# Recurrence phase: key PSUM buffer goes from two halves of a bank to one buffer, with shifted issue slots

A Trainium2 kernel in raw Bass, reviewed for correctness before it was run.

## The reference

~~~python
import numpy as np
import jax
import jax.numpy as jnp
def _softmax(x, axis=-1):
    return jax.nn.softmax(x, axis=axis)
def _gelu(x):
    return jax.nn.gelu(x, approximate=True)
def _silu(x):
    return jax.nn.silu(x)
def _sigmoid(x):
    return jax.nn.sigmoid(x)
def _layernorm(x, axis=-1, eps=1e-05):
    m = jnp.mean(x, axis=axis, keepdims=True)
    v = jnp.var(x, axis=axis, keepdims=True)
    return (x - m) / jnp.sqrt(v + eps)
def _scatter_add(tgt, idx, src, axis=0):
    return tgt.at[idx].add(src)
def _segment_sum(src, seg, n):
    return jax.ops.segment_sum(src, seg, n)
kernel_name = 'mk_lm_tower_d1_tok_ids1024_r4_8096b7'
def setup_inputs(seed: int=0):
    np.random.seed(seed)
    _w = jnp.asarray
    def _rec_inputs():
        import jax
        import jax.numpy as jnp
        _rk = jax.random.key(seed)
        x = jax.random.randint(jax.random.fold_in(_rk, 1), (32, 128), 0, 64, jnp.int32)
        return x
    x = _rec_inputs()
    def _L0_tok_setup():
        import jax, jax.numpy as jnp
        import numpy as np
        B, S, E, C, H = (8, 256, 256, 64, 16)
        LN_EPS = 1e-05
        key = jax.random.key(seed)
        ks = jax.random.split(key, 12)
        sc = 0.02
        return {'input_seq': jax.random.randint(ks[0], (B, S), 0, C, dtype=jnp.int64), 'emb_W': jax.random.normal(ks[1], (E, C), jnp.float32) * sc, 'emb_b': jax.random.normal(ks[2], (E,), jnp.float32) * sc, 'Wq': jax.random.normal(ks[3], (E, E), jnp.float32) * sc, 'bq': jax.random.normal(ks[4], (E,), jnp.float32) * sc, 'Wk': jax.random.normal(ks[5], (E, E), jnp.float32) * sc, 'bk': jax.random.normal(ks[6], (E,), jnp.float32) * sc, 'Wv': jax.random.normal(ks[7], (E, E), jnp.float32) * sc, 'bv': jax.random.normal(ks[8], (E,), jnp.float32) * sc, 'Wo': jax.random.normal(ks[9], (E, E), jnp.float32) * sc, 'bo': jax.random.normal(ks[10], (E,), jnp.float32) * sc}
    _L0_tok_all = _L0_tok_setup()
    _L0_tok_in = {k: v for k, v in _L0_tok_all.items() if k in ('emb_W', 'emb_b', 'Wq', 'bq', 'Wk', 'bk', 'Wv', 'bv', 'Wo', 'bo')}
    del _L0_tok_all
    def _L0_attn_setup():
        import jax, jax.numpy as jnp
        import numpy as np
        B, S, HID, NH = (8, 1024, 256, 16)
        D = HID // NH
        LN_EPS = 1e-05
        def _l2norm(a):
            n = jnp.sqrt(jnp.sum(a * a, axis=-1, keepdims=True))
            return a / jnp.maximum(n, 1e-12)
        key = jax.random.key(seed)
        ks = jax.random.split(key, 8)
        s = 0.02
        x = jax.random.normal(ks[0], (B, S, HID), jnp.float32)
        Wq = jax.random.normal(ks[1], (HID, NH * D), jnp.float32) * s
        Wk = jax.random.normal(ks[2], (HID, NH * D), jnp.float32) * s
        Wv = jax.random.normal(ks[3], (HID, NH * D), jnp.float32) * s
        Wbeta = jax.random.normal(ks[4], (HID, NH), jnp.float32) * s
        Wg = jax.random.normal(ks[5], (HID, NH * D), jnp.float32) * s
        Wout = jax.random.normal(ks[6], (NH * D, HID), jnp.float32) * s
        ln_g = jnp.ones((NH * D,), jnp.float32)
        ln_b = jnp.zeros((NH * D,), jnp.float32)
        return {'x': x, 'Wq': Wq, 'Wk': Wk, 'Wv': Wv, 'Wbeta': Wbeta, 'Wg': Wg, 'Wout': Wout, 'ln_g': ln_g, 'ln_b': ln_b}
    _L0_attn_all = _L0_attn_setup()
    _L0_attn_in = {k: v for k, v in _L0_attn_all.items() if k in ('Wq', 'Wk', 'Wv', 'Wbeta', 'Wg', 'Wout', 'ln_g', 'ln_b')}
    del _L0_attn_all
    def _L0_ffn_setup():
        import jax, jax.numpy as jnp
        import numpy as np
        B, S, D, E, H, K = (64, 512, 256, 32, 1024, 8)
        key = jax.random.key(seed)
        k0, k1, k2, k3 = jax.random.split(key, 4)
        x = jax.random.normal(k0, (B, S, D), jnp.float32)
        gate_w = jax.random.normal(k1, (E, D), jnp.float32) * (1.0 / np.sqrt(D))
        gate_b = jnp.zeros((E,), jnp.float32)
        w1 = jax.random.normal(k2, (E, D + 1, H), jnp.float32) * (1.0 / np.sqrt(D + 1))
        w2 = jax.random.normal(k3, (E, H + 1, D), jnp.float32) * (1.0 / np.sqrt(H + 1))
        return {'x': x, 'gate_w': gate_w, 'gate_b': gate_b, 'w1': w1, 'w2': w2}
    _L0_ffn_all = _L0_ffn_setup()
    _L0_ffn_in = {k: v for k, v in _L0_ffn_all.items() if k in ('gate_w', 'gate_b', 'w1', 'w2')}
    del _L0_ffn_all
    return {'x': x, 'L0_tok_emb_W': _L0_tok_in['emb_W'], 'L0_tok_emb_b': _L0_tok_in['emb_b'], 'L0_tok_Wq': _L0_tok_in['Wq'], 'L0_tok_bq': _L0_tok_in['bq'], 'L0_tok_Wk': _L0_tok_in['Wk'], 'L0_tok_bk': _L0_tok_in['bk'], 'L0_tok_Wv': _L0_tok_in['Wv'], 'L0_tok_bv': _L0_tok_in['bv'], 'L0_tok_Wo': _L0_tok_in['Wo'], 'L0_tok_bo': _L0_tok_in['bo'], 'L0_attn_Wq': _L0_attn_in['Wq'], 'L0_attn_Wk': _L0_attn_in['Wk'], 'L0_attn_Wv': _L0_attn_in['Wv'], 'L0_attn_Wbeta': _L0_attn_in['Wbeta'], 'L0_attn_Wg': _L0_attn_in['Wg'], 'L0_attn_Wout': _L0_attn_in['Wout'], 'L0_attn_ln_g': _L0_attn_in['ln_g'], 'L0_attn_ln_b': _L0_attn_in['ln_b'], 'L0_ffn_gate_w': _L0_ffn_in['gate_w'], 'L0_ffn_gate_b': _L0_ffn_in['gate_b'], 'L0_ffn_w1': _L0_ffn_in['w1'], 'L0_ffn_w2': _L0_ffn_in['w2']}
def reference(x, L0_tok_emb_W, L0_tok_emb_b, L0_tok_Wq, L0_tok_bq, L0_tok_Wk, L0_tok_bk, L0_tok_Wv, L0_tok_bv, L0_tok_Wo, L0_tok_bo, L0_attn_Wq, L0_attn_Wk, L0_attn_Wv, L0_attn_Wbeta, L0_attn_Wg, L0_attn_Wout, L0_attn_ln_g, L0_attn_ln_b, L0_ffn_gate_w, L0_ffn_gate_b, L0_ffn_w1, L0_ffn_w2):
    import jax
    import jax.numpy as jnp
    def _L0_tok_ref(input_seq, emb_W, emb_b, Wq, bq, Wk, bk, Wv, bv, Wo, bo):
        import jax, jax.numpy as jnp
        import numpy as np
        B, S, E, C, H = (8, 256, 256, 64, 16)
        LN_EPS = 1e-05
        emb = emb_W.T[input_seq] + emb_b
        b, s, e = emb.shape
        d = e // H
        q = (emb @ Wq.T + bq).reshape(b, s, H, d)
        k = (emb @ Wk.T + bk).reshape(b, s, H, d)
        v = (emb @ Wv.T + bv).reshape(b, s, H, d)
        scores = jnp.einsum('bqhd,bkhd->bhqk', q, k) / jnp.sqrt(jnp.float32(d))
        probs = jax.nn.softmax(scores, axis=-1)
        ctx = jnp.einsum('bhqk,bkhd->bqhd', probs, v).reshape(b, s, e)
        attn_out = ctx @ Wo.T + bo
        y = attn_out + emb
        mu = jnp.mean(y, axis=(1, 2), keepdims=True)
        var = jnp.var(y, axis=(1, 2), keepdims=True)
        return (y - mu) / jnp.sqrt(var + LN_EPS)
    def _L0_attn_ref(x, Wq, Wk, Wv, Wbeta, Wg, Wout, ln_g, ln_b):
        import jax, jax.numpy as jnp
        import numpy as np
        B, S, HID, NH = (8, 1024, 256, 16)
        D = HID // NH
        LN_EPS = 1e-05
        def _l2norm(a):
            n = jnp.sqrt(jnp.sum(a * a, axis=-1, keepdims=True))
            return a / jnp.maximum(n, 1e-12)
        b, s, _ = x.shape
        nh = Wbeta.shape[1]
        d = Wq.shape[1] // nh
        q = _l2norm((x @ Wq).reshape(b, s, nh, d))
        k = _l2norm((x @ Wk).reshape(b, s, nh, d))
        v = (x @ Wv).reshape(b, s, nh, d)
        beta = jax.nn.sigmoid(x @ Wbeta)
        qT = jnp.moveaxis(q, 1, 0)
        kT = jnp.moveaxis(k, 1, 0)
        vT = jnp.moveaxis(v, 1, 0)
        bT = jnp.moveaxis(beta, 1, 0)
        state0 = jnp.zeros((b, nh, d, d), x.dtype)
        def step(state, inp):
            qt, kt, vt, bt = inp
            kk = kt[..., :, None] * kt[..., None, :]
            bb = bt[..., None, None]
            state = state * (1.0 - bb * kk) + bb * (vt[..., :, None] * kt[..., None, :])
            out_t = jnp.einsum('bhij,bhj->bhi', state, qt)
            return (state, out_t)
        _, outs = jax.lax.scan(step, state0, (qT, kT, vT, bT))
        out = jnp.moveaxis(outs, 0, 1).reshape(b, s, nh * d)
        mu = jnp.mean(out, axis=-1, keepdims=True)
        var = jnp.mean((out - mu) ** 2, axis=-1, keepdims=True)
        out = (out - mu) / jnp.sqrt(var + LN_EPS) * ln_g + ln_b
        out = out * jax.nn.silu(x @ Wg)
        return out @ Wout
    def _L0_ffn_ref(x, gate_w, gate_b, w1, w2):
        import jax, jax.numpy as jnp
        import numpy as np
        B, S, D, E, H, K = (64, 512, 256, 32, 1024, 8)
        b, s, d = x.shape
        logits = jnp.einsum('bsd,ed->bse', x, gate_w) + gate_b
        probs = jax.nn.softmax(logits, axis=-2)
        vals_t, idx_t = jax.lax.top_k(probs.transpose(0, 2, 1), K)
        vals = vals_t.transpose(0, 2, 1)
        idx = idx_t.transpose(0, 2, 1)
        flat_idx = idx.reshape(b, K * E)
        tok = jnp.take_along_axis(x, flat_idx[:, :, None], axis=1)
        tok = tok.reshape(b, K, E, d)
        merged = jnp.einsum('bked,bke->bed', tok, vals)
        ones = jnp.ones(merged.shape[:-1] + (1,), merged.dtype)
        h = jnp.einsum('bei,eih->beh', jnp.concatenate([merged, ones], -1), w1)
        h = jax.nn.gelu(h, approximate=False)
        o = jnp.einsum('bej,ejo->beo', jnp.concatenate([h, ones], -1), w2)
        out_tok = jnp.einsum('beo,bke->bkeo', o, vals).reshape(b, K * E, d)
        out = jnp.zeros_like(x).at[jnp.arange(b)[:, None], flat_idx].add(out_tok)
        return out
    h = _L0_tok_ref(x, L0_tok_emb_W, L0_tok_emb_b, L0_tok_Wq, L0_tok_bq, L0_tok_Wk, L0_tok_bk, L0_tok_Wv, L0_tok_bv, L0_tok_Wo, L0_tok_bo)
    h = h + _L0_attn_ref(_layernorm(h, axis=-1), L0_attn_Wq, L0_attn_Wk, L0_attn_Wv, L0_attn_Wbeta, L0_attn_Wg, L0_attn_Wout, L0_attn_ln_g, L0_attn_ln_b)
    h = h + _L0_ffn_ref(_layernorm(h, axis=-1), L0_ffn_gate_w, L0_ffn_gate_b, L0_ffn_w1, L0_ffn_w2)
    return h
_drawn_inputs = setup_inputs
def setup_inputs(seed=0):
    import zlib
    import numpy as np
    out = dict(_drawn_inputs(seed))
    spreads = {'L0_attn_ln_g': (1.0, 0.6), 'L0_attn_ln_b': (0.0, 0.8), 'L0_ffn_gate_b': (0.0, 2.0)}
    factors = {'L0_tok_Wq': 200.0,
     'L0_tok_bq': 200.0,
     'L0_tok_Wk': 200.0,
     'L0_tok_bk': 200.0,
     'L0_ffn_gate_w': 8.0,
     'L0_ffn_w1': 8.0,
     'L0_ffn_w2': 8.0}
    for name, (base, spread) in spreads.items():
        noise = np.random.default_rng([zlib.crc32(name.encode()), seed]).standard_normal(out[name].shape)
        drawn = base * np.exp(spread * noise) if base else spread * noise
        out[name] = jnp.asarray(drawn.astype(out[name].dtype))
    for name, factor in factors.items():
        out[name] = (out[name] * factor).astype(out[name].dtype)
    return out
~~~

## The kernel before

This version failed with a data race:

~~~text
PsumBankConflict: PSUM bank conflict (core 0): PE WRITE(ps_k) and the earlier DVE READ(ps_k) both use PSUM bank 7, partitions 0-31, and nothing orders them: the earlier instruction is DVE instruction #504 and engine PE is only synchronized with DVE instructions through #501. Two engines may not access one 2048-byte PSUM bank within the same 32-partition quadrant at the same time, reads included and whether or not their bytes overlap (here partitions 0-127 on DVE and 0-127 on PE): the bank is one single-ported RAM per partition and the hardware does not arbitrate. On trn2 the NEFF runs to completion and NRT reports TRAINIUM_NC_ERROR_TYPE_PSUM_COLLISION (NRT_EXEC_COMPLETED_WITH_ERR, code 1004), a colliding read can return corrupted data and a colliding Activation or DVE write is mostly dropped; measured for every pairing of a PE write, an Activation read or write and a DVE read or write in one block, clean across quadrants and across banks. Order the two with a semaphore wait, or put them on different banks. (neuron-cc's scheduler fences such pairs, in a pass concourse does not run; Tile serializes the accesses to each PSUM bank.)
Prior Instruction I-2073 : DVE TensorTensor out=[dt.float32@xtab1_set+1024:[[2048, 128], [1, 1024]]] in=[dt.float32@tab_set:R[DVE_tmp_2078][[16384, 128], [1, 8], [16, 8], [0, 16]], dt.float32@ps_k_set+128:[[512, 128], [0, 8], [1, 128]]] op=AluOpType.mult  update:S[rt_dve]++1
[cut]
~~~

Parts that the change does not touch are left out, as marked.

~~~python
import concourse.bass as bass
from concourse import mybir
from contextlib import ExitStack
F32 = mybir.dt.float32
I32 = mybir.dt.int32
ALU = mybir.AluOpType
ACT = mybir.ActivationFunctionType
AX = mybir.AxisListType
P = 128
B, T = 32, 128
E, C = 256, 64
H, D = 16, 16
X, HID, TOPK = 32, 1024, 8
KT = E // P
PAIRS = B // 2
HP = H // 2
GB = P // H
QB = P // X
QUADS = B // QB
NPROJ = 4 * E + H
HT = HID // P
EPS = 1e-5
BIG = 1e30
START = 16
class Chain:
    def __init__(self, eng, sem):
        self.eng, self.sem, self.base, self.k, self.i, self.per, self.first = eng, sem, 0, 0, None, 0, 0
    def value(self):
        if self.i is None:
            return self.base + self.k
        return self.i * self.per + (self.base + self.k - self.first * self.per)
    def link(self, ins):
        self.k += 1
        ins.then_inc(self.sem, 1)
        self.eng.wait_ge(self.sem, self.value())
    def enter(self, i, per, first=0):
        self.base, self.k, self.i, self.per, self.first = self.base + self.k, 0, i, per, first
    def leave(self, end):
        assert self.k == self.per, (self.k, self.per)
        self.base, self.k, self.i = self.base + (end - self.first) * self.per, 0, None
def tower(nc, a, out):
    with ExitStack() as life:
        sems = {}
        fresh = []
        def sem(name):
            assert name not in sems, name
            sems[name] = life.enter_context(nc.semaphore(name))
            if "chain" not in name:
                fresh.append(sems[name])
            return sems[name]
        def sb(ctx, name, shape, dt=F32, side=None):
            return ctx.enter_context(nc.sbuf_tensor(name, shape, dt, **({"side": side} if side else {})))
        def pb(ctx, name, width):
            return ctx.enter_context(nc.psum_tensor(name, [P, width], F32))
# ... lines 55 to 59 left out
        m["rec_out"] = nc.dram_tensor("rec_out", [B, E, T], F32, kind="Internal").ap()
        m["exp_out"] = nc.dram_tensor("exp_out", [B, X, E], F32, kind="Internal").ap()
        m["ident"] = sb(life, "ident", [P, P])
        m["mhalf"] = sb(life, "mhalf", [P, PAIRS])
        for name, shape in (("w_out", [P, KT, E]), ("lng", [P, E]), ("lnb", [P, E]), ("gw", [X, E]), ("gb", [P, 1])):
# ... lines 65 to 80 left out
        with ExitStack() as mid:
            recurrence(nc, a, m, sem, lambda n, s, d=F32: sb(mid, n, s, d), lambda n, w: pb(mid, n, w))
        held.close()
        for name, shape in (("h2", [P, B, E]), ("picked", [P, QUADS, T]), ("merged", [P, KT, X, B]),
# ... lines 85 to 116 left out
def token_attention(nc, a, m, sem, sb):
    ident, onehot, h_tab = m["ident"], m["onehot"], m["h_tab"]
    emb_w = sb("emb_w", [P, KT, C])
    emb_bc = sb("emb_bc", [P, KT])
# ... lines 121 to 141 left out
    with ExitStack() as ctx:
        ps = [ctx.enter_context(nc.psum_tensor(f"s_ps{i}", [P, 512], F32)) for i in range(8)]
# ... lines 144 to 178 left out
        def _(pool):
            pch = Chain(pool, sem("p_chain0"))
            pch.link(nc.gpsimd.memset(ident[:], 0.0))
            pch.link(nc.gpsimd.affine_select(out=ident[:], in_=ident[:], compare_op=ALU.not_equal, fill=1.0,
                                             base=0, pattern=[[-1, P]], channel_multiplier=1))
            for s in range(2):
# ... lines 185 to 199 left out
            for s in range(2):
                pch.link(nc.gpsimd.memset(same_half[s * C:(s + 1) * C, s * C:(s + 1) * C], 1.0))
            nc.gpsimd.tensor_tensor(ident64[:], ident[:, 0:C], ident[:, C:P], ALU.add).then_inc(masks, 1)
        @block.vector
        def _(dve):
# ... lines 205 to 242 left out
        def _(pe):
            pe.wait_ge(masks, START + 1)
            for n in range(4):
                pe.wait_ge(ld_w, START + 16 * 4)
                for ki in range(KT):
                    for ko in range(KT):
                        last = nc.tensor.transpose(ps[n][:, ki * E + ko * P:ki * E + (ko + 1) * P],
                                                   w_nat[:, n, ko, ki * P:(ki + 1) * P], ident[:])
                last.then_inc(w_tp, 1)
            pe.wait_ge(emb_ok, START + 1)
# ... lines 253 to 265 left out
            for k in range(KT):
                last = nc.tensor.transpose(ps[5][:, E + k * P:E + (k + 1) * P], emb_t[:, k], ident[:])
            last.then_inc(e_tp, 1)
            pe.wait_ge(q_ok, START + 1)
# ... lines 270 to 278 left out
    with ExitStack() as ctx:
        def sbx(n, s):
            return ctx.enter_context(nc.sbuf_tensor(n, s, F32))
# ... lines 282 to 290 left out
        ps_t = [ctx.enter_context(nc.psum_tensor(f"ps_t{i}", [P, HP * P], F32)) for i in range(2)]
        ps_c = [ctx.enter_context(nc.psum_tensor(f"ps_c{i}", [P, 512], F32)) for i in range(2)]
        ps_y = [ctx.enter_context(nc.psum_tensor(f"ps_y{i}", [P, 512], F32)) for i in range(2)]
# ... lines 294 to 299 left out
        TURNS = PAIRS // 2
# ... lines 301 to 386 left out
        def _(pe):
            def transpose_prob(i, s):
                pe.wait_ge(ex_ok[s], START + i + 1)
                pe.wait_ge(pt_ok[s], START + i)
                for g in range(HP):
                    last = nc.tensor.transpose(ps_t[s][:, g * P:(g + 1) * P], prob[s][:, g * P:(g + 1) * P], ident[:])
                last.then_inc(pt_mm[s], 1)
            def context(i, s):
# ... lines 395 to 401 left out
            def transpose_context(i, s):
                pe.wait_ge(cx_ok[s], START + i + 1)
                pe.wait_ge(y_ok[s], START + i)
                for k in range(KT):
                    last = nc.tensor.transpose(ps_y[s][:, k * P:(k + 1) * P], cx[s][:, k * P:(k + 1) * P], ident[:])
                last.then_inc(ct_mm[s], 1)
            def project(i, s):
# ... lines 409 to 428 left out
UN = 8
UNITS = PAIRS * UN
TV = 2 * PAIRS
HB = E // KT // D
IB = 4
UT = 2 * IB * T
def recurrent_inputs(nc, a, m, sem, sb):
    ident, h_tab, g_tab = m["ident"], m["h_tab"], m["g_tab"]
    cnt, stats6, same_half, tab = m["cnt"], m["stats6"], m["same_half"], m["tab"]
    w_all = sb("w_all", [P, KT, NPROJ])
# ... lines 439 to 449 left out
    with ExitStack() as ctx:
        ps = ctx.enter_context(nc.psum_tensor("st_ps", [P, 2, 512], F32))
# ... lines 452 to 486 left out
    with ExitStack() as ctx:
        def sbx(n, s):
            return ctx.enter_context(nc.sbuf_tensor(n, s, F32))
# ... lines 490 to 498 left out
        ps_x = [ctx.enter_context(nc.psum_tensor(f"ps_x{i}", [P, 512], F32)) for i in range(2)]
        ps_qk = ctx.enter_context(nc.psum_tensor("ps_qk", [P, 2 * E], F32))
        ps_vg = ctx.enter_context(nc.psum_tensor("ps_vg", [P, 2 * E], F32))
# ... lines 502 to 507 left out
        TURNS = PAIRS // 2
# ... lines 509 to 531 left out
                ch.link(nc.vector.tensor_tensor(
                    tab[:, bass.ds(r, 1), 0:2].rearrange("p o j (h d) -> p (o j h) d", d=D),
                    raw[s][:].rearrange("p (h d) -> p h d", d=D),
                    rnorm[s][:].unsqueeze(2).broadcast_to([P, 2 * H, D]), ALU.mult))
                nc.vector.tensor_tensor(tab[:, bass.ds(r, 1), 2].rearrange("p o (h d) -> p (o h) d", d=D),
                                        tab[:, bass.ds(r, 1), 1].rearrange("p o (h d) -> p (o h) d", d=D),
                                        beta[s][:].unsqueeze(2).broadcast_to([P, H, D]), ALU.mult).then_inc(tb_ok[s], 1)
            def step(t, new=True, old=True):
                for s in range(2):
                    if new:
                        rows(t, s, 2 * t + s)
                for s in range(2):
                    if old:
                        values(t - 1, s, 2 * (t - 1) + s)
                        norms(t - 1, s)
                        table(t - 1, s, 2 * (t - 1) + s)
            step(0, old=False)
            with nc.vector.Fori(1, TURNS) as t:
                ch.enter(t, 2 * (1 + 13 + 1), 1)
                step(t)
            ch.leave(TURNS)
            step(TURNS, new=False)
        @block.scalar
        def _(act):
            def copy_rows(i, s):
                act.wait_ge(xt_mm[s], START + i + 1)
                act.wait_ge(pj_mm[s], START + i)
                nc.scalar.copy(x1_t[s][:].rearrange("p k c -> p (k c)"), ps_x[s][:, 0:E]).then_inc(xt_ok[s], 1)
            def squares(i, s):
                act.wait_ge(pj_mm[s], START + i + 1)
                act.wait_ge(tb_ok[s], START + i)
                nc.scalar.activation(beta[s][:], ps_x[s][:, E:E + H], ACT.Sigmoid)
                nc.scalar.activation(sig[s][:], ps_vg[:, E:], ACT.Sigmoid).then_inc(sg_ok[s], 1)
                nc.scalar.copy(raw[s][:], ps_qk[:])
                nc.scalar.square(sq[s][:], ps_qk[:].rearrange("p (h d) -> p h d", d=D)).then_inc(sq_ok[s], 1)
            def step(t, new=True, old=True):
                for s in range(2):
                    if old:
                        squares(t - 1, s)
                    if new:
                        copy_rows(t, s)
            step(0, old=False)
            with nc.scalar.Fori(1, TURNS) as t:
                step(t)
            step(TURNS, new=False)
        @block.tensor
        def _(pe):
            def transpose_rows(i, s):
                pe.wait_ge(x_ok[s], START + i + 1)
                pe.wait_ge(sg_ok[s], START + i)
                for k in range(KT):
                    last = nc.tensor.transpose(ps_x[s][:, k * P:(k + 1) * P], x1[s][:, k * P:(k + 1) * P], ident[:])
                last.then_inc(xt_mm[s], 1)
            def project(i, s):
                pe.wait_ge(xt_ok[s], START + i + 1)
                pe.wait_ge(sq_ok[1 - s], START + i + s)
                pe.wait_ge(vg_free[1 - s], START + i + s)
                for dst, lo, n in ((ps_qk[:], 0, 2 * E), (ps_vg[:], 2 * E, 2 * E), (ps_x[s][:, E:E + H], 4 * E, H)):
                    for k in range(KT):
                        last = nc.tensor.matmul(dst, x1_t[s][:, k], w_all[:, k, lo:lo + n],
                                                start=k == 0, stop=k == KT - 1)
                last.then_inc(pj_mm[s], 1)
            def step(t, new=True, old=True):
                for s in range(2):
                    if old:
                        project(t - 1, s)
                    if new:
                        transpose_rows(t, s)
            step(0, old=False)
            with nc.tensor.Fori(1, TURNS) as t:
                step(t)
            step(TURNS, new=False)
        @block.sync
        def _(sp):
            m["start"](sp)
class Unit:
    def __init__(self, i, n):
        while n >= 2 * UN:
            i, n = i + 1, n - 2 * UN
        while n < 0:
            i, n = i - 1, n + 2 * UN
        self.i, self.n = i, n
        self.u = 2 * UN * i + n
        self.pair, self.s = 2 * i + n // UN, n // UN
        self.v = 4 * i + n // 4
        self.k, self.block = n // 4 % 2, n % 4
        self.first = n % UN == 0
def recurrence(nc, a, m, sem, sb, pb):
    ident, onehot, tab, sel, rec_out = m["ident"], m["onehot"], m["tab"], m["sel"], m["rec_out"]
    xtab = [sb(f"xtab{i}", [P, D, P]) for i in range(2)]
    utab = [sb(f"utab{i}", [P, D, P]) for i in range(2)]
    hot = [sb(f"hot{i}", [P, T]) for i in range(2)]
    q_st = [sb(f"q_st{i}", [P, E]) for i in range(2)]
    q_pos = [sb(f"q_pos{i}", [P, 2, KT, T]) for i in range(2)]
    fac = [sb(f"fac{i}", [P, UT]) for i in range(2)]
    state = [sb(f"state{i}", [P, UT]) for i in range(4)]
    read = [sb(f"read{i}", [P, 2, IB, T]) for i in range(2)]
    osb = [sb(f"osb{i}", [P, 2, T]) for i in range(2)]
    ps_x = pb("ps_xf", UT)
    ps_u = [pb(f"ps_up{i}", UT) for i in range(2)]
    ps_o = pb("ps_o", 512)
    ps_k = pb("ps_k", 512)
    TURNS = PAIRS // 2
    with ExitStack() as ctx:
        block = ctx.enter_context(nc.Block())
        (k_ok, st_ok, q_mm, q_ok, x_mm, u_mm, a_ok, t_dve, t_pool, sc_ok, rd_ok, sm_ok, oe_ok, o_st) = (
            sem(n) for n in ("rk_ok", "rst_ok", "rq_mm", "rq_ok", "rx_mm", "ru_mm", "ra_ok", "rt_dve", "rt_pool",
                             "rsc_ok", "rrd_ok", "rsm_ok", "roe_ok", "rec_st"))
        o_w, o_ld = sem("o_w"), sem("o_ld")
        m["o_st"], m["o_w"], m["o_ld"] = o_st, o_w, o_ld
        @block.sync
        def _(sp):
            m["start"](sp)
            dst = rec_out.rearrange("(r b) (k m i) t -> r k i m b t", b=2, k=KT, i=IB)
            def store(i, w):
                v = 4 * i + w
                sp.wait_ge(oe_ok, START + v + 1)
                for ii in range(IB):
                    sp.dma_start(dst[bass.ds(2 * i + w // 2, 1), w % 2, ii].rearrange("o m b t -> (o m) b t"),
                                 osb[w % 2][32 * ii:32 * ii + 32]).then_inc(o_st, 16)
            load_output_constants(sp, a, m, o_w)
            for w in range(4):
                store(0, w)
            sp.wait_ge(o_st, START + 64 * 4)
            load_quad(sp, m, 0)
            with nc.sync.Fori(1, TURNS) as i:
                for w in range(4):
                    store(i, w)
        @block.gpsimd
        def _(pool):
            def readout(i, n):
                x = Unit(i, n)
                pool.wait_ge(sc_ok, START + x.u + 1)
                pool.wait_ge(sm_ok, START + x.u - 1)
                if x.first:
                    pool.wait_ge(q_ok, START + x.pair + 1)
                nc.gpsimd.tensor_tensor(read[n % 2][:], state[n % 4][:].rearrange("p (b i t) -> p b i t", b=2, i=IB),
                                        q_pos[x.s][:, :, x.k].unsqueeze(2).broadcast_to([P, 2, IB, T]), ALU.mult)\
                    .then_inc(rd_ok, 1)
            def late_updates(i, n):
                x = Unit(i, n)
                pool.wait_ge(u_mm, START + x.u - 4)
                k_feat = tab[:, bass.ds(x.pair, 1), 1, x.k * P:(x.k + 1) * P].rearrange("p o c -> p (o c)")
                out, feat = table_views(m, utab, x, 1, 1)
                nc.gpsimd.tensor_tensor(out, feat, k_feat.rearrange("p (h j) -> p h j", j=D).unsqueeze(1)
                                        .broadcast_to([P, D // 2, HB, D]), ALU.mult).then_inc(t_pool, 1)
            def turn(i, last=False):
                for n in range(2 * UN):
                    readout(i, n)
                    if n % 4 == 3 and not (last and n == 2 * UN - 1):
                        late_updates(i, n + 1)
            late_updates(0, 0)
            with nc.gpsimd.Fori(0, TURNS - 1) as i:
                turn(i)
            turn(TURNS - 1, last=True)
        @block.scalar
        def _(act):
            def statics(i, n):
                x = Unit(i, n)
                act.wait_ge(u_mm, START + x.u - UN)
                act.wait_ge(x_mm, START + x.u - UN)
                act.wait_ge(q_mm, START + x.pair - 1)
                nc.scalar.copy(hot[x.s][:].unsqueeze(1), onehot[:, bass.ds(x.pair, 1)])
                nc.scalar.copy(q_st[x.s][:].unsqueeze(1), tab[:, bass.ds(x.pair, 1), 0]).then_inc(st_ok, 1)
            def queries(i, n):
                x = Unit(i, n)
                act.wait_ge(q_mm, START + x.pair + 1)
                act.wait_ge(rd_ok, START + x.u - UN)
                nc.scalar.copy(q_pos[x.s][:], ps_x[:].rearrange("p (b w) -> p b w", b=2)[:, :, 0:KT * T]
                               .rearrange("p b (k t) -> p b k t", k=KT)).then_inc(q_ok, 1)
            def factors(i, n):
                x = Unit(i, n)
                act.wait_ge(x_mm, START + x.u + 1)
                act.wait_ge(sc_ok, START + x.u - 1)
                nc.scalar.activation(fac[n % 2][:].rearrange("p (n t) -> p n t", t=T)[:, :, 1:],
                                     ps_x[:].rearrange("p (n t) -> p n t", t=T)[:, :, 1:],
                                     ACT.Copy, bias=1.0, scale=-1.0).then_inc(a_ok, 1)
            def outputs(i, n):
                x = Unit(i, n)
                act.wait_ge(sm_ok, START + 4 * x.v + 4)
                if not (isinstance(x.v, int) and x.v < 2):
                    act.wait_ge(o_st, START + 64 * (x.v - 1))
                nc.scalar.copy(osb[x.k][:], ps_o[:, x.k * 256:(x.k + 1) * 256].rearrange("p (b t) -> p b t", b=2))\
                    .then_inc(oe_ok, 1)
            def turn(i, first=False, last=False):
                for n in range(2 * UN):
                    if n % UN == 1 and not (last and n > UN):
                        statics(i, n - 1 + UN)
                    if not (last and n == 2 * UN - 1):
                        if n % UN == UN - 1:
                            queries(i, n + 1)
                        factors(i, n + 1)
                    if n % 4 == 2 and not (first and n == 2):
                        outputs(i, n - 6)
            statics(0, 0)
            queries(0, 0)
            factors(0, 0)
            turn(0, first=True)
            with nc.scalar.Fori(1, TURNS - 1) as i:
                turn(i)
            turn(TURNS - 1, last=True)
            outputs(TURNS - 1, 2 * UN - 4)
        @block.vector
        def _(dve):
            ch = Chain(dve, sem("v_chain4"))
            def tables(i, n, piece):
                x = Unit(i, n)
                which, half = ((0, 0), (1, 0), (0, 1))[piece]
                dve.wait_ge(k_ok, START + x.pair + 1)
                dve.wait_ge(u_mm if which else x_mm, START + x.u - 4)
                out, feat = table_views(m, utab if which else xtab, x, which, half)
                nc.vector.tensor_tensor(out, feat, ps_k[:, x.s * E + x.k * P:x.s * E + (x.k + 1) * P]
                                        .rearrange("p (h j) -> p h j", j=D).unsqueeze(1)
                                        .broadcast_to([P, D // 2, HB, D]), ALU.mult).then_inc(t_dve, 1)
            def scan(i, n):
                x = Unit(i, n)
                dve.wait_ge(a_ok, START + x.u + 1)
                dve.wait_ge(u_mm, START + x.u + 1)
                dve.wait_ge(rd_ok, START + x.u - 3)
                nc.vector.tensor_tensor_scan(state[n % 4][:], fac[n % 2][:], ps_u[n % 2][:], 0.0, ALU.mult, ALU.add)\
                    .then_inc(sc_ok, 1)
            def turn(i, last=False):
                for n in range(2 * UN):
                    scan(i, n)
                    if n % 4 < 3 and not (last and n >= 2 * UN - 4):
                        tables(i, n - n % 4 + 4, n % 4)
            for f in fac:
                ch.link(nc.vector.memset(f[:].rearrange("p (n t) -> p n t", t=T)[:, :, 0], 0.0))
            for piece in range(3):
                tables(0, 0, piece)
            with nc.vector.Fori(0, TURNS - 1) as i:
                turn(i)
            turn(TURNS - 1, last=True)
        @block.tensor
        def _(pe):
            def keys(i, n):
                x = Unit(i, n)
                pe.wait_ge(t_dve, START + 3 * (x.v - 2))
                nc.tensor.matmul(ps_k[:, x.s * E:(x.s + 1) * E], ident[:],
                                 tab[:, bass.ds(x.pair, 1), 1].rearrange("p o c -> p (o c)"),
                                 start=True, stop=True).then_inc(k_ok, 1)
            def expand(dst, col, stationary, pos):
                last = None
                for b in range(2):
                    rows = slice(b * C, (b + 1) * C)
                    last = nc.tensor.matmul(dst[:, b * 512 + col * T:b * 512 + (col + 1) * T], stationary[rows],
                                            pos[rows], start=True, stop=True)
                return last
            def queries(i, n):
                x = Unit(i, n)
                pe.wait_ge(st_ok, START + x.pair + 1)
                pe.wait_ge(a_ok, START + x.u)
                for k in range(KT):
                    last = expand(ps_x, k, q_st[x.s][:, k * P:(k + 1) * P], hot[x.s])
                last.then_inc(q_mm, 1)
            def updates(i, n):
                x = Unit(i, n)
                if x.block == 0:
                    pe.wait_ge(t_dve, START + 3 * x.v + 2)
                if x.block == 2:
                    pe.wait_ge(t_pool, START + x.v + 1)
                pe.wait_ge(sc_ok, START + x.u - 1)
                for ii in range(IB):
                    last = expand(ps_u[n % 2], ii, utab[x.k][:, IB * x.block + ii], hot[x.s])
                last.then_inc(u_mm, 1)
            def factors(i, n):
                x = Unit(i, n)
                if x.block % 2 == 0:
                    pe.wait_ge(t_dve, START + 3 * x.v + (3 if x.block else 1))
                if x.first:
                    pe.wait_ge(q_ok, START + x.pair + 1)
                else:
                    pe.wait_ge(a_ok, START + x.u)
                for ii in range(IB):
                    last = expand(ps_x, ii, xtab[x.k][:, IB * x.block + ii], hot[x.s])
                last.then_inc(x_mm, 1)
            def sums(i, n):
                x = Unit(i, n)
                pe.wait_ge(rd_ok, START + x.u + 1)
                if x.block == 0:
                    pe.wait_ge(oe_ok, START + x.v - 1)
                for ii in range(IB):
                    last = nc.tensor.matmul(ps_o[32 * ii:32 * ii + 32, x.k * 256:(x.k + 1) * 256], sel[:, x.block],
                                            read[n % 2][:, :, ii], start=x.block == 0, stop=x.block == IB - 1,
                                            skip_group_check=True)
                last.then_inc(sm_ok, 1)
            def turn(i, first=False, last=False):
                for n in range(2 * UN):
                    if not (last and n == 2 * UN - 1):
                        if n % UN == UN - 1:
                            queries(i, n + 1)
                        updates(i, n + 1)
                        factors(i, n + 1)
                    if n % UN == 2 and not (last and n > UN):
                        keys(i, n - 2 + UN)
                    if not (first and n < 2):
                        sums(i, n - 2)
            keys(0, 0)
            queries(0, 0)
            updates(0, 0)
            factors(0, 0)
            turn(0, first=True)
            with nc.tensor.Fori(1, TURNS - 1) as i:
                turn(i)
            turn(TURNS - 1, last=True)
            for n in range(2 * UN - 2, 2 * UN):
                sums(TURNS - 1, n)
def table_views(m, dst, x, which, half):
    rows = slice(half * D // 2, (half + 1) * D // 2)
    feat = m["tab"][:, bass.ds(x.pair, 1), 2 + which, x.k * P:(x.k + 1) * P].rearrange("p o (h i) -> p i (o h)", i=D)
    return (dst[x.k][:, rows].rearrange("p i (h j) -> p i h j", j=D),
            feat[:, rows].unsqueeze(3).broadcast_to([P, D // 2, HB, D]))
def load_output_constants(eng, a, m, done):
    eng.dma_start(m["w_out"][:], a["L0_attn_Wout"].rearrange("(k p) o -> p k o", p=P)).then_inc(done, 16)
    eng.dma_start(m["lng"][:], bcast_rows(a["L0_attn_ln_g"])).then_inc(done, 16)
    eng.dma_start(m["lnb"][:], bcast_rows(a["L0_attn_ln_b"])).then_inc(done, 16)
    eng.dma_start(m["gw"][:], a["L0_ffn_gate_w"]).then_inc(done, 16)
    for j in range(QB):
        eng.dma_start(m["gb"][j * X:(j + 1) * X], a["L0_ffn_gate_b"].unsqueeze(1)).then_inc(done, 16)
def load_quad(eng, m, i):
    eng.dma_start(m["ao"][:].rearrange("p j k t -> p (j k) t"),
                  m["rec_out"][bass.ds(QB * i, QB)].rearrange("b (k p) t -> p (b k) t", p=P)).then_inc(m["o_ld"], 16)
def recurrent_outputs(nc, a, m, sem, sb, replace_tables):
    ident, onehot, h_tab, g_tab, mhalf = m["ident"], m["onehot"], m["h_tab"], m["g_tab"], m["mhalf"]
    h2, picked, merged, rec_out = m["h2"], m["picked"], m["merged"], m["rec_out"]
    w_out, lng, lnb, gw, gb = m["w_out"], m["lng"], m["lnb"], m["gw"], m["gb"]
    gw_t = sb("gw_t", [P, KT, X])
    hot = sb("hot_q", [P, QB, T])
    hq = sb("hq", [P, 2, E])
    ao, gq = m["ao"], m["gq"]
    bn = sb("bn_q", [P, QB, 6])
    mean = sb("mean_q", [P, 2, QB])
    tmp = sb("tmp_q", [P, QB])
    idle = sb("idle", [P, TOPK])
    ve = sb("ve_q", [P, 2, QB])
    rs = sb("rs_q", [P, 2, QB])
    z = sb("z_q", [P, QB, E])
    z_t = sb("z_t", [P, QB, KT, P])
    x2 = sb("x2", [P, QB, E])
    x2_t = sb("x2_t", [P, QB, KT, P])
    lg = sb("lg_q", [P, T])
    nmx = sb("nmx", [P, 1])
    den = sb("den", [P, 1])
    rden = sb("rden_q", [P, 1])
    pr = sb("pr", [P, T])
    top8 = sb("top8", [P, TOPK])
    rep = sb("rep", [P, T])
    pm = sb("pm", [P, T])
    pm_t = sb("pm_t", [P, P])
    with ExitStack() as ctx:
        ps_a = ctx.enter_context(nc.psum_tensor("pq_a", [P, QB, E], F32))
        ps_g = ctx.enter_context(nc.psum_tensor("pq_g", [P, QB, E], F32))
        ps_z = ctx.enter_context(nc.psum_tensor("pq_z", [P, QB, E], F32))
        ps_h = ctx.enter_context(nc.psum_tensor("pq_h", [P, QB, E], F32))
        names = ("o_gwt", "o_gwt_ok", "o_hot", "o_at", "o_gt", "o_zn", "o_z", "o_zt",
                 "o_ztok", "o_h", "o_hc", "o_x", "o_xt", "o_xtok", "o_lg", "o_nm", "o_ex", "o_pm", "o_pt", "o_ptok",
                 "o_mm", "o_mc", "o_pmc", "o_zs")
        (o_gwt, o_gwt_ok, o_hot, o_at, o_gt, o_zn, o_z, o_zt, o_ztok, o_h, o_hc, o_x, o_xt,
         o_xtok, o_lg, o_nm, o_ex, o_pm, o_pt, o_ptok, o_mm, o_mc, o_pmc, o_zs) = (sem(n) for n in names)
        w1_ld, w2_ld = ([[sem(f"{n}{s}{h}") for h in range(2)] for s in range(2)] for n in ("w1_ld", "w2_ld"))
        o_ld, o_w, o_st = m["o_ld"], m["o_w"], m["o_st"]
        wbias, hot_zero = sem("wbias"), sem("hot_zero")
        o_bn, o_pow = ([sem(f"{n}{k}") for k in range(2)] for n in ("o_bn", "o_pow"))
        m["w1_ld"], m["w2_ld"], m["wbias"] = w1_ld, w2_ld, wbias
        pch, ch = Chain(nc.gpsimd, sem("p_chain1")), Chain(nc.vector, sem("v_chain5"))
        def sync_program(sp, tail):
            m["start"](sp)
            if tail:
                for h in range(2):
                    load_w1(sp, a, QB, h, m["w1_sb"][1], w1_ld[1])
                for h in range(2):
                    load_w2(sp, a, QB, h, m["w2_sb"][1], w2_ld[1])
                return
            sp.wait_ge(o_st, START + 64 * TV)
            def load(i):
                sp.wait_ge(o_at, START + i)
                load_quad(sp, m, i)
            with nc.sync.Fori(1, 3) as i:
                load(i)
            load_bias(sp, a, m, wbias)
            for h in range(2):
                load_w1(sp, a, 0, h, m["w1_sb"][0], w1_ld[0])
            for h in range(2):
                load_w2(sp, a, 0, h, m["w2_sb"][0], w2_ld[0])
            with nc.sync.Fori(3, QUADS) as i:
                load(i)
        def scalar_head(act):
            act.wait_ge(o_gwt, START + 1)
            nc.scalar.copy(gw_t[:], ps_z[:, 0, 0:KT * X].rearrange("p (k x) -> p k x", k=KT)).then_inc(o_gwt_ok, 1)
            act.wait_ge(hot_zero, START + 1)
        def scalar_program(act, tail):
            def copy_x2(i):
                act.wait_ge(o_xt, START + i + 1)
                nc.scalar.copy(x2_t[:].rearrange("p j k c -> p (j k c)"), ps_z[:].rearrange("p j e -> p (j e)"))\
                    .then_inc(o_xtok, 1)
            def exponential(i):
# ... lines 928 to 1014 left out
        def vector_program(dve, tail):
            def statistics(src, n, i):
                for j in range(QB):
                    if n == 1 and j % 2 == 0:
                        dve.wait_ge(o_hc, START + 2 * i + j // 2 + 1)
                    last = nc.vector.bn_stats(bn[:, j], src[:, j])
# ... lines 1021 to 1083 left out
        def tensor_head(pe):
            pe.wait_ge(o_w, START + 16 * 8)
            for k in range(KT):
                last = nc.tensor.transpose(ps_z[:, 0, k * X:(k + 1) * X], gw[:, k * P:(k + 1) * P], ident[0:X, 0:X])
            last.then_inc(o_gwt, 1)
            pe.wait_ge(o_gwt_ok, START + 1)
        def tensor_program(pe, tail):
            def transpose_in(i):
                pe.wait_ge(o_ld, START + 16 * i + 16)
                pe.wait_ge(o_zn, START + i)
                for j in range(QB):
                    for k in range(KT):
                        last = nc.tensor.transpose(ps_a[:, j, k * P:(k + 1) * P], ao[:, j, k], ident[:])
                last.then_inc(o_at, 1)
            def gates(i, older):
# ... lines 1099 to 1104 left out
            def transpose_z(i, older):
                pe.wait_ge(o_z, START + i + 1)
                pe.wait_ge(o_xtok, START + older)
                for j in range(QB):
                    for k in range(KT):
                        last = nc.tensor.transpose(ps_z[:, j, k * P:(k + 1) * P], z[:, j, k * P:(k + 1) * P], ident[:])
                last.then_inc(o_zt, 1)
            def residual_and_project(i):
# ... lines 1113 to 1121 left out
            def transpose_x2(i):
                pe.wait_ge(o_x, START + i + 1)
                pe.wait_ge(o_ztok, START + i + 1)
                for j in range(QB):
                    for k in range(KT):
                        last = nc.tensor.transpose(ps_z[:, j, k * P:(k + 1) * P], x2[:, j, k * P:(k + 1) * P], ident[:])
                last.then_inc(o_xt, 1)
            def logits(i):
# ... lines 1130 to 1135 left out
            def merge(i):
                pe.wait_ge(o_pm, START + i + 1)
                nc.tensor.transpose(ps_g[:, 1, 0:P], pm[:], ident[:]).then_inc(o_pt, 1)
                pe.wait_ge(o_ptok, START + i + 1)
                for j in range(QB):
# ... lines 1141 to 1199 left out
def experts(nc, a, m, sem, sb):
    ident, merged, exp_out = m["ident"], m["merged"], m["exp_out"]
    w1, w2, b1, b2, w1_ld, w2_ld = m["w1_sb"], m["w2_sb"], m["b1_sb"], m["b2_sb"], m["w1_ld"], m["w2_ld"]
    mq = [sb(f"mq{s}", [P, KT, QB, B]) for s in range(2)]
# ... lines 1204 to 1207 left out
    with ExitStack() as ctx:
        ps_1 = [ctx.enter_context(nc.psum_tensor(f"ps_1{s}", [P, HID], F32)) for s in range(2)]
        ps_t = ctx.enter_context(nc.psum_tensor("ps_ht", [P, HT, P], F32))
        ps_2 = [ctx.enter_context(nc.psum_tensor(f"ps_2{s}", [P, 512], F32)) for s in range(2)]
# ... lines 1212 to 1215 left out
        TURNS = X // QB // 2
        @block.scalar
        def _(act):
            def operands(i, s):
                q = 2 * i + s
                act.wait_ge(l2[s], START + 2 * i)
                nc.scalar.copy(mq[s][:], merged[:, :, bass.ds(QB * q, QB)])
                nc.scalar.copy(sel[s][:], ident[0:X, bass.ds(QB * q, QB)].unsqueeze(2)
                               .broadcast_to([X, QB, B])).then_inc(mq_ok, 1)
            def hidden(i, s):
# ... lines 1226 to 1276 left out
        def _(pe):
# ... lines 1278 to 1293 left out
            def transpose_hidden(i, s):
                pe.wait_ge(gl, START + 2 * i + s + 1)
                pe.wait_ge(htok, START + 4 * i + 2 * s)
                for h in range(2):
                    for n in range(h * HT // 2, (h + 1) * HT // 2):
                        last = nc.tensor.transpose(ps_t[:, n], hg[:].rearrange("q (p n) -> q n p", n=HT)[:, n], ident[:])
                    last.then_inc(ht, 1)
            def second_layer(i, s):
# ... lines 1302 to 1327 left out
def combine(nc, m, sem, out):
    h2, picked, exp_out = m["h2"], m["picked"], m["exp_out"]
    with ExitStack() as ctx:
        def sbx(n, s):
            return ctx.enter_context(nc.sbuf_tensor(n, s, F32))
        oq = sbx("oq", [P, QUADS, E])
        res = [sbx(f"res{s}", [P, QB, E]) for s in range(2)]
        ps_o = [ctx.enter_context(nc.psum_tensor(f"ps_fo{j}", [P, 512], F32)) for j in range(QB)]
        ps_o2 = [ctx.enter_context(nc.psum_tensor(f"ps_go{j}", [P, 512], F32)) for j in range(QB)]
# ... lines 1337 to 1342 left out
        TURNS = QUADS // 2
# ... lines 1344 to 1382 left out
_INS = ["x", "L0_tok_emb_W", "L0_tok_emb_b", "L0_tok_Wq", "L0_tok_bq", "L0_tok_Wk", "L0_tok_bk", "L0_tok_Wv",
# ... lines 1384 to 1386 left out
def kernel(**inputs):
# ... lines 1388 to 1393 left out
    for name in _INS:
        v = _np.ascontiguousarray(inputs[name])
        arrays[f"in_{name}"] = v
        args[name] = nc.dram_tensor(f"in_{name}", v.shape, _mybir.dt.from_np(v.dtype), kind="ExternalInput").ap()
    out = nc.dram_tensor("out_dram", (B, T, E), _mybir.dt.float32, kind="ExternalOutput").ap()
# ... lines 1399 to 1402 left out
~~~

## The change

The change makes PE and its readers take turns on the two PSUM banks that hold `ps_k` and `ps_o`. `ps_k` shrinks to one pair's keys, and `keys` waits until all six DVE table reads of the previous pair are done. `sums` now starts a block group only after ACT has evacuated the previous group. To hide the longer waits, `keys` is issued one unit later and `outputs` one unit earlier.

~~~diff
--- before.py
+++ after.py
@@ -629,9 +629,9 @@
     osb = [sb(f"osb{i}", [P, 2, T]) for i in range(2)]
     ps_x = pb("ps_xf", UT)
     ps_u = [pb(f"ps_up{i}", UT) for i in range(2)]
     ps_o = pb("ps_o", 512)
-    ps_k = pb("ps_k", 512)
+    ps_k = pb("ps_k", E)
     TURNS = PAIRS // 2
     with ExitStack() as ctx:
         block = ctx.enter_context(nc.Block())
         (k_ok, st_ok, q_mm, q_ok, x_mm, u_mm, a_ok, t_dve, t_pool, sc_ok, rd_ok, sm_ok, oe_ok, o_st) = (
@@ -720,10 +720,10 @@
                     if not (last and n == 2 * UN - 1):
                         if n % UN == UN - 1:
                             queries(i, n + 1)
                         factors(i, n + 1)
-                    if n % 4 == 2 and not (first and n == 2):
-                        outputs(i, n - 6)
+                    if n % 4 == 1 and not (first and n == 1):
+                        outputs(i, n - 5)
             statics(0, 0)
             queries(0, 0)
             factors(0, 0)
             turn(0, first=True)
@@ -739,9 +739,9 @@
                 which, half = ((0, 0), (1, 0), (0, 1))[piece]
                 dve.wait_ge(k_ok, START + x.pair + 1)
                 dve.wait_ge(u_mm if which else x_mm, START + x.u - 4)
                 out, feat = table_views(m, utab if which else xtab, x, which, half)
-                nc.vector.tensor_tensor(out, feat, ps_k[:, x.s * E + x.k * P:x.s * E + (x.k + 1) * P]
+                nc.vector.tensor_tensor(out, feat, ps_k[:, x.k * P:(x.k + 1) * P]
                                         .rearrange("p (h j) -> p h j", j=D).unsqueeze(1)
                                         .broadcast_to([P, D // 2, HB, D]), ALU.mult).then_inc(t_dve, 1)
             def scan(i, n):
                 x = Unit(i, n)
@@ -765,10 +765,10 @@
         @block.tensor
         def _(pe):
             def keys(i, n):
                 x = Unit(i, n)
-                pe.wait_ge(t_dve, START + 3 * (x.v - 2))
-                nc.tensor.matmul(ps_k[:, x.s * E:(x.s + 1) * E], ident[:],
+                pe.wait_ge(t_dve, START + 3 * x.v)
+                nc.tensor.matmul(ps_k[:], ident[:],
                                  tab[:, bass.ds(x.pair, 1), 1].rearrange("p o c -> p (o c)"),
                                  start=True, stop=True).then_inc(k_ok, 1)
             def expand(dst, col, stationary, pos):
                 last = None
@@ -808,9 +808,9 @@
             def sums(i, n):
                 x = Unit(i, n)
                 pe.wait_ge(rd_ok, START + x.u + 1)
                 if x.block == 0:
-                    pe.wait_ge(oe_ok, START + x.v - 1)
+                    pe.wait_ge(oe_ok, START + x.v)
                 for ii in range(IB):
                     last = nc.tensor.matmul(ps_o[32 * ii:32 * ii + 32, x.k * 256:(x.k + 1) * 256], sel[:, x.block],
                                             read[n % 2][:, :, ii], start=x.block == 0, stop=x.block == IB - 1,
                                             skip_group_check=True)
@@ -821,10 +821,10 @@
                         if n % UN == UN - 1:
                             queries(i, n + 1)
                         updates(i, n + 1)
                         factors(i, n + 1)
-                    if n % UN == 2 and not (last and n > UN):
-                        keys(i, n - 2 + UN)
+                    if n % UN == 3 and not (last and n > UN):
+                        keys(i, n - 3 + UN)
                     if not (first and n < 2):
                         sums(i, n - 2)
             keys(0, 0)
             queries(0, 0)
~~~

## The check

The check is the build for the chip, then a run in the instruction-level simulator with its race detector on. The run must end, and the outputs must be finite and agree with the reference within bounds. The ways it can end:

A. it passes
B. a data race: two accesses to the same memory (SBUF, PSUM or DRAM) that nothing orders, a PSUM bank conflict among them
C. a semaphore race: a wait that different increments can meet, or an increment or clear that is not ordered with a wait and can change what the wait sees
D. deadlock or hang: instructions wait on each other for ever, whether the build finds the cycle, the simulator stops, or the run times out
E. NaN or inf turns up in an output or on the way
F. wrong values: finite, but they differ from the reference by more than the check allows
G. a read of memory that was never written or still holds another tile's data, or an access out of bounds
H. the build refuses the kernel: no space, an operand or instruction that the hardware rules do not allow, or a check of the builder such as low-precision accumulation
I. the chip stops the program with an error

## The review, before the run

Notation: `Unit` gives u = 16i+n, v = u//4 and pair = u//8, with TURNS = 8. That makes 128 units, 32 values of v and 16 pairs.

**ps_k (PE writes, DVE reads).**
- DVE issues three `tables` per v, each incrementing `t_dve`. `keys` always gets the first unit of a pair, so x.v = 2·pair.
- `pe.wait_ge(t_dve, START + 3 * x.v)` therefore requires all six reads of the previous pair. DVE reads only after `k_ok >= pair + 1`, so the bank has one user at a time.
- The reported pair was `keys(i, 8)` against `tables(i, 4, 2)`. That read is increment 3(4i+1)+3 = 3(4i+2), exactly the new threshold.
- The index `x.k * P:(x.k + 1) * P` stays inside the 256 columns.
- `keys` runs 1 + 2·8 − 1 = 16 times, one per pair.

**Deadlock through keys.**
- In PE turn n=3, `updates(4)` already waits for `sc_ok >= 16i+3`, which is scan 2. `keys` then needs `tables(i,4,2)`, which directly follows scan 2 on DVE.
- That table needs only `x_mm >= 16i` and an old `k_ok`, so nothing waits on this `keys`.
- The first user, `tables(i,8,0)`, comes after scan 4, and scan 4's update was issued before `keys`. Slot n=11 repeats the pattern with scan 10.
- The old slot n=2 would have come before PE's own wait on scan 2. The move shortens the stall.

**ps_o (PE writes, ACT reads).**
- `outputs(v)` waits for `sm_ok >= 4v+4`. The next write is block 0 of v+1, which now waits for `oe_ok >= v+1`. Reads and writes of this bank alternate strictly.
- `start` at block 0 clears the written bits of both column halves in a quadrant. The other half is complete and already read, so nothing is lost.
- `outputs(i, n - 5)` at n = 1, 5, 9, 13 covers v = 4i−1, 4i, 4i+1, 4i+2. With the first skipped and the tail call `outputs(TURNS - 1, 2 * UN - 4)`, that is 32 in order.

**Deadlock through outputs.**
- ACT at n=1 runs `factors(2)`, then waits for sums of unit 16i−1. PE issues those at the end of its turn n=1.
- PE turn 2 runs `factors(3)` before `sums(0)`, so ACT's next work is already fed. Besides its own readout (`rd_ok`), `sums(0)` needs only the ACT n=1 output.
- In the last turn, sums of unit 12 at n=14 need v=30, issued by ACT at n=13. This closes.

**Other banks.**
- `ps_x`: queries and non-first factors wait for `a_ok >= u`; first factors wait for `q_ok`.
- `ps_u`: updates wait for `sc_ok >= u-1`, two buffers in separate banks.
- Space is 2+4+1+1 banks, so it fits.

**SBUF buffers.**
- `xtab`/`utab` (`u - 4`), `state` (`u - 3`), `read` (`u - 1`), `fac` (`u - 1`), `hot`/`q_st` (`u - UN`) and `q_pos` (`rd_ok`, `u - UN`) each cover their reuse distance.
- None of these waits changed.

**Least trusted place.** `act.wait_ge(o_st, START + 64 * (x.v - 1))` should mean that stores through v−2 have finished.
- Store v−1 may already be in flight on the same semaphore. Its four DMAs add up to 64, so the threshold does not strictly identify store v−2. The Trainium skill's DMA page ("DMA: Bandwidth & Descriptors") advises one semaphore per in-flight slot.
- This wait is untouched. The earlier failure lies in the first pair of a turn, possibly the first trip, so that run may not have reached it.
- Outputs are four units apart, each with a 1024-column scan and pool product, so the older store should have landed long before. A strict detector could still object.
- The mid-loop `sp.wait_ge(o_st, START + 64 * 4)` is exact, because SP issues nothing further before it.

**Later phases.** `recurrent_outputs`, `experts` and `combine` were not reached by the failing run. Visible waits there are per bank (`o_hc`, `START + 2 * i + j // 2 + 1`) or cover whole buffers, but much of that code is hidden.

**Numerics.** Only order and placement change; values and dtypes stay the same.

Chances: A 65%, B 14%, C 9%, D 3%, E 1%, F 4%, G 1%, H 2%, I 1%.

Forecast: A

## The result

The version failed with a semaphore race.

~~~text
SemaphoreRace: Activation (I-1706) waits for semaphore $177 rec_st >= 80, which can be met by SP (I-1261) (incremented it to 16), SP (I-1273) (incremented it to 32), SP (I-1274) (incremented it to 48), SP (I-1275) (incremented it to 64), SP (I-1276) (incremented it to 80) and also by SP (I-1261) (incremented it to 16), SP (I-1278) (incremented it to 96), SP (I-1279) (incremented it to 112), SP (I-1280) (incremented it to 128), SP (I-1281) (incremented it to 144): on hardware the wait may pass after either.
~~~

## The repair

A later version passed the same check. Against the failing version:

~~~diff
--- before.py
+++ after.py
@@ -628,37 +628,39 @@
     read = [sb(f"read{i}", [P, 2, IB, T]) for i in range(2)]
     osb = [sb(f"osb{i}", [P, 2, T]) for i in range(2)]
     ps_x = pb("ps_xf", UT)
     ps_u = [pb(f"ps_up{i}", UT) for i in range(2)]
     ps_o = pb("ps_o", 512)
     ps_k = pb("ps_k", E)
     TURNS = PAIRS // 2
     with ExitStack() as ctx:
         block = ctx.enter_context(nc.Block())
-        (k_ok, st_ok, q_mm, q_ok, x_mm, u_mm, a_ok, t_dve, t_pool, sc_ok, rd_ok, sm_ok, oe_ok, o_st) = (
+        (k_ok, st_ok, q_mm, q_ok, x_mm, u_mm, a_ok, t_dve, t_pool, sc_ok, rd_ok, sm_ok, oe_ok) = (
             sem(n) for n in ("rk_ok", "rst_ok", "rq_mm", "rq_ok", "rx_mm", "ru_mm", "ra_ok", "rt_dve", "rt_pool",
-                             "rsc_ok", "rrd_ok", "rsm_ok", "roe_ok", "rec_st"))
+                             "rsc_ok", "rrd_ok", "rsm_ok", "roe_ok"))
+        o_st = [sem(f"rec_st{k}") for k in range(KT)]
         o_w, o_ld = sem("o_w"), sem("o_ld")
         m["o_st"], m["o_w"], m["o_ld"] = o_st, o_w, o_ld
         @block.sync
         def _(sp):
             m["start"](sp)
             dst = rec_out.rearrange("(r b) (k m i) t -> r k i m b t", b=2, k=KT, i=IB)
             def store(i, w):
                 v = 4 * i + w
                 sp.wait_ge(oe_ok, START + v + 1)
                 for ii in range(IB):
                     sp.dma_start(dst[bass.ds(2 * i + w // 2, 1), w % 2, ii].rearrange("o m b t -> (o m) b t"),
-                                 osb[w % 2][32 * ii:32 * ii + 32]).then_inc(o_st, 16)
+                                 osb[w % 2][32 * ii:32 * ii + 32]).then_inc(o_st[w % 2], 16)
             load_output_constants(sp, a, m, o_w)
             for w in range(4):
                 store(0, w)
-            sp.wait_ge(o_st, START + 64 * 4)
+            for k in range(KT):
+                sp.wait_ge(o_st[k], START + 64 * 2)
             load_quad(sp, m, 0)
             with nc.sync.Fori(1, TURNS) as i:
                 for w in range(4):
                     store(i, w)
         @block.gpsimd
         def _(pool):
             def readout(i, n):
                 x = Unit(i, n)
                 pool.wait_ge(sc_ok, START + x.u + 1)
@@ -704,19 +706,19 @@
                 act.wait_ge(x_mm, START + x.u + 1)
                 act.wait_ge(sc_ok, START + x.u - 1)
                 nc.scalar.activation(fac[n % 2][:].rearrange("p (n t) -> p n t", t=T)[:, :, 1:],
                                      ps_x[:].rearrange("p (n t) -> p n t", t=T)[:, :, 1:],
                                      ACT.Copy, bias=1.0, scale=-1.0).then_inc(a_ok, 1)
             def outputs(i, n):
                 x = Unit(i, n)
                 act.wait_ge(sm_ok, START + 4 * x.v + 4)
                 if not (isinstance(x.v, int) and x.v < 2):
-                    act.wait_ge(o_st, START + 64 * (x.v - 1))
+                    act.wait_ge(o_st[x.k], START + 64 * x.pair)
                 nc.scalar.copy(osb[x.k][:], ps_o[:, x.k * 256:(x.k + 1) * 256].rearrange("p (b t) -> p b t", b=2))\
                     .then_inc(oe_ok, 1)
             def turn(i, first=False, last=False):
                 for n in range(2 * UN):
                     if n % UN == 1 and not (last and n > UN):
                         statics(i, n - 1 + UN)
                     if not (last and n == 2 * UN - 1):
                         if n % UN == UN - 1:
                             queries(i, n + 1)
@@ -896,19 +898,20 @@
         pch, ch = Chain(nc.gpsimd, sem("p_chain1")), Chain(nc.vector, sem("v_chain5"))
         def sync_program(sp, tail):
             m["start"](sp)
             if tail:
                 for h in range(2):
                     load_w1(sp, a, QB, h, m["w1_sb"][1], w1_ld[1])
                 for h in range(2):
                     load_w2(sp, a, QB, h, m["w2_sb"][1], w2_ld[1])
                 return
-            sp.wait_ge(o_st, START + 64 * TV)
+            for k in range(KT):
+                sp.wait_ge(o_st[k], START + 64 * PAIRS)
             def load(i):
                 sp.wait_ge(o_at, START + i)
                 load_quad(sp, m, i)
             with nc.sync.Fori(1, 3) as i:
                 load(i)
             load_bias(sp, a, m, wbias)
             for h in range(2):
                 load_w1(sp, a, 0, h, m["w1_sb"][0], w1_ld[0])
             for h in range(2):
~~~

## Why

The fault is one ACT wait on a semaphore shared by two output buffers. Each `store` issues four DMAs, all with `.then_inc(o_st, 16)`, whether the source is `osb[0]` or `osb[1]`. Before refilling a buffer, `outputs` runs `act.wait_ge(o_st, START + 64 * (x.v - 1))`. This is meant to say that store v−2, the last reader of the same `osb`, has finished.

The message fits v = 2. With START = 16 the threshold is 16 + 64·1 = 80. In `turn(0, first=True)` the calls at n = 5, 9 and 13 are `outputs(0, 0)`, `outputs(0, 4)` and `outputs(0, 8)`, that is v = 0, 1 and 2. `outputs(0, 8)` refills `osb[0]`, which store 0 reads.

On SP, `store(0, 0)` and `store(0, 1)` each wait only for `oe_ok`. Store 1 needs `oe_ok >= START + 2`, which `outputs(0, 4)` supplies, and nothing makes SP wait for store 0 first. So when ACT reaches v = 2, eight DMAs of 16 may be in flight on `rec_st`.

The four of store 0 raise it from 16 to 80. The four of store 1 also add 64, so increments of theirs could stand in for missing ones of store 0 and bring it to 80. The message lists exactly these two sets of four: I-1273 to I-1276, and I-1278 to I-1281, the latter logged as reaching 96 to 144. The wait may therefore pass while store 0 still reads `osb[0]`.

The same shape recurs at later v, because store v−1 may be in flight beside store v−2. The exception is v = 5. Store 4 is issued only after `sp.wait_ge(o_st, START + 64 * 4)`, so stores 0 to 3 are then complete.

The change under review did not write this wait. It stood unaltered in the version before, which stopped on the `ps_k` bank conflict. In trip 0 the old `keys(0, 8)` sits at PE n = 2, while `outputs(0, 8)` needs `sums` of unit 11, issued at PE n = 13. A first-trip conflict would thus come first. The old message does not name the trip, so this is consistent but not proven. The new run shows no bank conflict before it stopped.

The repair removes the race with three edits:
- `o_st = [sem(f"rec_st{k}") for k in range(KT)]` makes one semaphore per buffer.
- `.then_inc(o_st[w % 2], 16)` ties each store to the buffer it reads.
- `act.wait_ge(o_st[x.k], START + 64 * x.pair)` counts stores of that buffer only.

Since v = 2·pair + k, exactly `pair` earlier stores used buffer k, and they add 64·pair. Store v itself waits for `oe_ok >= START + v + 1`, which this same `outputs` raises after its wait. So no surplus increment can exist, and the threshold needs every one of those DMAs. This cures the ordering and does not merely silence the check.

The SP waits, `START + 64 * 2` and `START + 64 * PAIRS` per semaphore, are bookkeeping for the split. The old totals, 64·4 and 64·TV, already covered every store issued by then. The later version passed the same check, so the `ps_k`, `ps_o` and slot edits stand.

The evidence does not settle whether any byte of `rec_out` was wrong in the failing run. It also does not show whether the old version would have failed here had it gone further (not run).

## On a chip

It could do harm: ACT may overwrite `osb[x.k]` while the older store still reads it, and wrong rows reach `rec_out` without an error. This rests on the code and on the Trainium skill's page "DMA: Bandwidth & Descriptors", which reports stale data seen on trn2 when two DMAs in flight shared one semaphore. How often the timing here would let it happen is not shown.

## The review in hindsight

The review named the cause but forecast A, with C at 9%. It quoted the right line, said that store v−1 "may already be in flight on the same semaphore", and saw that its four DMAs "add up to 64".

The step that went wrong is "the older store should have landed long before". That puts expected timing in place of an order. Except at v = 5, nothing in the code holds store v−1 back until store v−2 lands: `store` itself waits only for `oe_ok`.

The review had the right criterion at hand. It called the mid-loop `sp.wait_ge(o_st, START + 64 * 4)` exact "because SP issues nothing further before it". Applied to `outputs` at v = 2, the same test gives up to eight DMAs issued against a threshold that needs four, which is a race before any run.

"This wait is untouched" was true but no comfort. As the review itself said, the earlier run may have stopped before reaching it.

## What to carry to other kernels

For each wait on a DMA semaphore, count every increment that may have been issued by then. If that total exceeds the threshold, the wait does not identify which transfer finished, unless the surplus transfers are issued only after the awaited ones have completed (as at v = 5 here). With double buffers, consider one semaphore per buffer, as in the repair, and apply the same count to each. After one race is fixed, recheck the unchanged waits further on, since the earlier run may have stopped before them; do not accept a likely duration as an order.
